# A change to a kernel

A Trainium2 kernel in raw Bass. Each change is traced through the code before it is run; then its result is given, and at the end why.

## The inputs

From the reference program:

~~~python
kernel_name = 'mk_gnn_preln_d4_gnn_r8_6fb394'
~~~

The reference program's inputs, by name, type and shape:

~~~text
x: float32 [6250, 96]
src: int32 [200000]
dst: int32 [200000]
edge_attr_32: float32 [200000, 32]
L0_gnn_W1_l: float32 [96, 96]
L0_gnn_b1: float32 [96]
L0_gnn_W1_r: float32 [96, 96]
L0_gnn_W2_l: float32 [96, 96]
L0_gnn_b2: float32 [96]
L0_gnn_W2_r: float32 [96, 96]
L1_gnn_W_self: float32 [96, 96]
L1_gnn_W_neigh: float32 [96, 96]
L1_gnn_b: float32 [96]
L2_gnn_W1_msg: float32 [96, 96]
L2_gnn_W1_edge: float32 [32, 96]
L2_gnn_W1_root: float32 [96, 96]
L2_gnn_b1: float32 [96]
L2_gnn_W2_msg: float32 [96, 96]
L2_gnn_W2_edge: float32 [32, 96]
L2_gnn_W2_root: float32 [96, 96]
L2_gnn_b2: float32 [96]
L3_gnn_W1: float32 [96, 96]
L3_gnn_b1: float32 [96]
L3_gnn_W2: float32 [96, 96]
L3_gnn_b2: float32 [96]
L3_gnn_gn1_w: float32 [96]
L3_gnn_gn1_b: float32 [96]
L3_gnn_gn1_a: float32 [96]
L3_gnn_gn2_w: float32 [96]
L3_gnn_gn2_b: float32 [96]
L3_gnn_gn2_a: float32 [96]
~~~

## The kernel

This version passes the check below. Parts that the changes do not touch are left out, as marked.

~~~python
from contextlib import ExitStack
import concourse.bass as bass
from concourse import mybir
P = 128
N, E, D, DE = 6250, 200000, 96, 32
TILES = -(-N // P)
NPAD = TILES * P
GROUP = 7
GROUPS = TILES // GROUP
HALF = 16
STEP = 2 * HALF
STEPS = -(-E // (P * STEP))
SLOTS = STEPS * STEP
TAIL = E - (P - 1) * SLOTS
MAIN, REST = 112, 15
QUAD = P // DE
BIG = 3.4028235e38
PAD_NODE = 8191
SRC_BITS = 13
WIN = 8
WINDOWS = NPAD // WIN
ROW = 32
ROWS = P * SLOTS // ROW
WIN_TILES = 3
WIN_ROWS = WIN_TILES * P // ROW
WIN_GROUP = 112
WIN_GROUPS = WINDOWS // WIN_GROUP
WIN_BLOCKS = TILES // WIN_GROUPS
QUARTER = 4
HOT_ROWS = QUARTER * WIN_TILES
CELLS = WIN * TILES
MAX_COUNT = 16.0
A_BUFS = 4
PARTS = 3
EPS = 1e-5
WEIGHTS = ["L0_gnn_W1_l", "L0_gnn_W1_r", "L0_gnn_W2_l", "L0_gnn_W2_r", "L1_gnn_W_self",
           "L1_gnn_W_neigh", "L2_gnn_W1_msg", "L2_gnn_W1_root", "L2_gnn_W2_msg",
           "L2_gnn_W2_root", "L3_gnn_W1", "L3_gnn_W2"]
BIASES = {"L0_gnn_W1_l": "L0_gnn_b1", "L0_gnn_W2_l": "L0_gnn_b2", "L1_gnn_W_self": "L1_gnn_b",
          "L2_gnn_W1_root": "L2_gnn_b1", "L2_gnn_W2_root": "L2_gnn_b2",
          "L3_gnn_W1": "L3_gnn_b1", "L3_gnn_W2": "L3_gnn_b2"}
NORMS = ["L3_gnn_gn1_w", "L3_gnn_gn1_b", "L3_gnn_gn1_a", "L3_gnn_gn2_w", "L3_gnn_gn2_b",
         "L3_gnn_gn2_a"]
STAGES = [
    ("setup",),
    ("norm",),
    ("edges", "h", "sum", "mean"),
    ("project", [("agg", "L0_gnn_W1_l"), ("h", "L0_gnn_W1_r")], "relu", "h2"),
    ("edges", "h2", "sum", "mean"),
    ("project", [("agg", "L0_gnn_W2_l"), ("h2", "L0_gnn_W2_r")], "add", "x"),
    ("norm",),
    ("edges", "h", "sum", "mean"),
    ("project", [("h", "L1_gnn_W_self"), ("agg", "L1_gnn_W_neigh")], "add", "x"),
    ("norm",),
    ("project", [("h", "L2_gnn_W1_msg")], "copy", "agg"),
    ("edges", "agg", "max", "some"),
    ("project", [("h", "L2_gnn_W1_root")], "leaky", "h2"),
    ("project", [("h2", "L2_gnn_W2_msg")], "copy", "agg"),
    ("edges", "agg", "max", "some"),
    ("project", [("h2", "L2_gnn_W2_root")], "leaky_add", "x"),
    ("norm",),
    ("edges", "h", "sum", "some"),
    ("project", [("agg", "L3_gnn_W1")], "copy", "agg2"),
    ("graphnorm", 0, "h", "h2"),
    ("edges", "h2", "sum", "some"),
    ("project", [("agg", "L3_gnn_W2")], "copy", "agg2"),
    ("graphnorm", 1, "h2", "x"),
]
def numbered():
    seen = {}
    for i, s in enumerate(STAGES):
        yield i, seen.get(s[0], 0), s
        seen[s[0]] = seen.get(s[0], 0) + 1
PASSES = [s for s in STAGES if s[0] == "edges"]
LOADS = 2 + len(WEIGHTS) + len(BIASES) + 2 * QUAD + len(NORMS)
class Chain:
    def __init__(self, engine, sem):
        self.engine, self.sem, self.n, self.reg, self.per = engine, sem, 0, None, 0
    def __call__(self, ins):
        self.n += 1
        ins.then_inc(self.sem, 1)
        self.engine.wait_ge(self.sem, self.n if self.reg is None else self.reg * self.per + self.n)
    def enter(self, reg, per, first=0):
        self.reg, self.per, self.at, self.first = reg, per, self.n, first
        self.n -= first * per
    def leave(self, trips):
        assert self.n == self.at + self.per - self.first * self.per
        self.n, self.reg = self.at + self.per * trips, None
def place(k):
    how = PASSES[k][2]
    return how, sum(s[2] == how for s in PASSES[:k])
def build(nc, a, out):
    f32, bf16, i32, f8 = mybir.dt.float32, mybir.dt.bfloat16, mybir.dt.int32, mybir.dt.float8e4
    ALU = mybir.AluOpType
    ACT = mybir.ActivationFunctionType
    AX = mybir.AxisListType
    with ExitStack() as ctx:
        def sb(name, shape, dt=f32):
            return ctx.enter_context(nc.sbuf_tensor(name, shape, dt))
        def sem(name):
            return ctx.enter_context(nc.semaphore(name))
        table = nc.dram_tensor("table", (NPAD, D), f32, kind="Internal").ap()
        running = nc.dram_tensor("running", (P * SLOTS, D), f32, kind="Internal").ap()
        keys = nc.dram_tensor("keys", (ROWS, ROW), i32, kind="Internal").ap()
        sample_rows = nc.dram_tensor("sample_rows", (P, SLOTS // ROW), f32, kind="Internal").ap()
        starts = nc.dram_tensor("starts", (NPAD + 1,), f32, kind="Internal").ap()
        adjacency = nc.dram_tensor("adjacency", (TILES, P, TILES * P // 2), bf16, kind="Internal").ap()
        edge_tail = nc.dram_tensor("edge_tail", (SLOTS, DE), f32, kind="Internal").ap()
        x = sb("x_sb", [P, TILES, D])
        h = sb("h_sb", [P, TILES, D])
        h2 = sb("h2_sb", [P, TILES, D])
        agg = sb("agg_sb", [P, TILES, D])
        tmp = sb("tmp_sb", [P, TILES, D])
        node_tile = {"x": x, "h": h, "h2": h2, "agg": agg, "agg2": tmp}
# ... lines 115 to 119 left out
        EDGE_WORDS, BLOCK_WORDS = 2 * HALF * (2 * D + DE), TILES * P // 4
# ... lines 121 to 125 left out
        parts = edge_buf[:, 0:TILES * PARTS * D // 2].bitcast(bf16).rearrange("p (t k f) -> p t k f", k=PARTS, f=D)
# ... lines 127 to 134 left out
        ident = sb("ident", [P, P])
# ... lines 136 to 188 left out
        end_i = sb("end_i", [P, TILES], i32)
        some = sb("some", [P, TILES])
        mean_scale = sb("mean_scale", [P, TILES])
        stat = sb("stat", [P, 2, TILES])
        prev_i = sb("prev_i", [P, 1], i32)
        col = sb("col", [P, 8])
        first_i = sb("first_i", [P, 1], i32)
# ... lines 196 to 198 left out
        w_all = sb("w_all", [D + 1, len(WEIGHTS), D])
        w_edge = sb("w_edge", [P, 2, QUAD, D])
        norm_p = sb("norm_p", [P, len(NORMS), D])
        node_stage = sb("node_stage", [P, 2, GROUP, D])
        nodeT = sb("nodeT", [D + 1, 2, GROUP, P])
        g_sum = sb("g_sum", [P, D])
        g_a = sb("g_a", [P, D])
        g_b = sb("g_b", [P, D])
        g_c = sb("g_c", [P, D])
        ps = ctx.enter_context(nc.psum_tensor("ps", [P, 8, 512], f32))
        ps_nodeT = [ps[0:D, 2 * i:2 * i + 2, :].rearrange("p b (t n) -> p (b t) n", n=P)[:, 0:GROUP, :]
                    for i in range(2)]
        ps_out = ps[:, 4:6, :].rearrange("p b (t n) -> p (b t) n", n=P)[:, 0:GROUP, 0:D]
        ps_outw = ps[:, 4:6, :].rearrange("p b (t n) -> p (b t) n", n=P)
        ps_eaT = [ps[:, i, :].rearrange("p (q n) -> p q n", n=P) for i in range(2)]
        ps_edge = ps[:, 2:6, 0:QUAD * D]
        ps_dec = ps[:, 0:2 * WIN_TILES, CELLS:CELLS + WIN_GROUP].rearrange("p (v k) n -> p v k n", v=2)
        ps_cells = ps[:, :, 0:CELLS].rearrange("p (b w) c -> p b w c", b=2)
        ps_bad = ps[:, 7, 0:1]
        ps_firsts = ps[:, 6, 0:P]
        ps_lastT = ps[0:D, 7, 0:P]
        ps_carry = ps[:, 7, 128:128 + D]
# ... lines 221 to 238 left out
        drained = sem("drained")
        std_in = sem("std_in")
        std_out = sem("std_out")
        sum_in = sem("sum_in")
        sum_out = sem("sum_out")
        def edge_set(name, passes):
            return dict(
                steps=sem(f"{name}_steps"),
                table_stored=sem(f"{name}_table_stored"),
                idx_ready=[sem(f"{name}_idx_ready{i}") for i in range(2)],
                gathered=[[sem(f"{name}_gathered{n}_{i}") for i in range(2)] for n in range(passes)],
                scanned=[sem(f"{name}_scanned{i}") for i in range(2)],
                stored=[sem(f"{name}_stored{i}") for i in range(2)],
                lastT_ready=sem(f"{name}_lastT_ready"),
                chain_ready=sem(f"{name}_chain_ready"),
                carry_ready=sem(f"{name}_carry_ready"),
                row_gathered=sem(f"{name}_row_gathered"),
                row_fixed=sem(f"{name}_row_fixed"),
                row_stored=sem(f"{name}_row_stored"),
                agg_gathered=sem(f"{name}_agg_gathered"))
        sets = {"sum": edge_set("sum", 5), "max": edge_set("max", 2)}
        ea_loaded = [sem(f"ea_loaded{i}") for i in range(2)]
        ea_turned = [sem(f"ea_turned{i}") for i in range(2)]
        eaT_ready = [sem(f"eaT_ready{i}") for i in range(2)]
        edge_ready = [sem(f"edge_ready{i}") for i in range(2)]
        edge_used = sem("edge_used")
        keys_made = sem("keys_made")
        keys_stored = sem("keys_stored")
        firsts_wide = sem("firsts_wide")
        firsts_turned = sem("firsts_turned")
# ... lines 269 to 284 left out
        bad_summed = sem("bad_summed")
        ok_ready = sem("ok_ready")
        dense_steps = sem("dense_steps")
        parts_ready = sem("parts_ready")
        a_loaded = [sem(f"a_loaded{i}") for i in range(A_BUFS)]
        a_used = [sem(f"a_used{i}") for i in range(A_BUFS)]
        acc_used = sem("acc_used")
        out_stored = sem("out_stored")
        marks = sem("marks")
        EDGE_PARTS = [(0, MAIN), (MAIN, P - 1), (P - 1, P)]
        def by_tile(v):
            return v.rearrange("(t p) f -> p t f", p=P)
# ... lines 297 to 300 left out
        LAST = TILES - 1
        LAST_N = N - LAST * P
# ... lines 303 to 305 left out
            def load_edges(to, v, done):
                for p0, p1 in EDGE_PARTS:
                    part = v[p0 * SLOTS:min(p1 * SLOTS, E)]
                    w = part.shape[0] // (p1 - p0)
                    sp.dma_start(to[p0:p1, 0:w], part.rearrange("(p s) -> p s", s=w)).then_inc(done, 16)
            def store_running(r, hf, q, n):
                sp.wait_ge(q["scanned"][hf], r + STEPS * n + 2)
                sp.dma_start(running_rows[:, bass.ds(r * (STEP * D) + hf * HALF * D, HALF * D)],
                             run[:, hf, :, :].rearrange("p s f -> p (s f)")).then_inc(q["stored"][hf], 16)
            def load_attributes(r, hf):
                at = bass.ds(r * (STEP * DE) + hf * HALF * DE, HALF * DE)
                for p0, p1 in EDGE_PARTS:
                    v = a["edge_attr_32"][p0 * SLOTS:p1 * SLOTS, :] if p1 < P else edge_tail
                    sp.dma_start(ea[p0:p1, hf, :, :].rearrange("p s f -> p (s f)"),
                                 v.rearrange("(p s) f -> p (s f)", s=SLOTS)[:, at]).then_inc(ea_loaded[hf], 16)
# ... lines 321 to 347 left out
            def store_blocks(first, end):
                with sp.Fori(first, end) as g:
                    for i in range(WIN_BLOCKS):
                        sp.wait_ge(cells_copied, g * (4 * WIN_BLOCKS) + 4 * i + 4 + 2)
                        sp.sem_inc(marks, 1)
                        sp.dma_start(adjacency[bass.ds(g * WIN_BLOCKS + i, 1), :, :].rearrange("a p n -> (a p) n"),
                                     block_stage[:, i, :, :].rearrange("p t n -> p (t n)").bitcast(bf16)
                                     ).then_inc(block_stored, 16)
                        sp.wait_ge(block_stored, g * (16 * WIN_BLOCKS) + 16 * i + 16)
                        sp.sem_inc(stage_free, 1)
# ... lines 358 to 405 left out
        def _(pool):
# ... lines 407 to 415 left out
            def gather(to, frm, idx, done):
                pool.indirect_dma_start(to, None, frm, bass.IndirectOffsetOnAxis(ap=idx, axis=0)
                                        ).then_inc(done, 16)
# ... lines 419 to 437 left out
            def edge_pass(q, n):
                with pool.Fori(0, STEPS) as r:
                    for hf in range(2):
                        pool.wait_ge(q["table_stored"], 16 * (n + 1))
                        pool.wait_ge(q["idx_ready"][hf], r + (STEPS + 1) * n + 1)
                        pool.wait_ge(q["scanned"][hf], r + STEPS * n + 1)
                        pool.sem_inc(marks, 1)
                        for s in range(HALF):
                            gather(msg[:, hf, s, :], table, idx_stage[:, hf, s:s + 1], q["gathered"][n][hf])
                for hf in range(2):
                    pool.wait_ge(q["stored"][hf], 16 * STEPS * (n + 1) + 16)
                gather(fix_row[:, :], running, first_i[:, :], q["row_gathered"])
                pool.wait_ge(q["row_fixed"], n + 1)
                pool.indirect_dma_start(running, bass.IndirectOffsetOnAxis(ap=first_i[:, :], axis=0),
                                        fixed[:, :], None).then_inc(q["row_stored"], 16)
                pool.wait_ge(q["row_stored"], 16 * (n + 1))
                for t in range(TILES):
                    gather(agg[:, t, :], running, end_i[:, t:t + 1], q["agg_gathered"])
            pool.wait_ge(ok_ready, 1)
            dense = pool.value_load(ok_i[0:1, 0:1], min_val=0, max_val=1)
            for i, k, stage in numbered():
# ... lines 459 to 467 left out
        def _(act):
            for s in (lhs_ready, *eaT_ready):
                act.sem_inc(s, 1)
            act.sem_inc(cells_copied, 2)
            def copy_keys(g):
                act.wait_ge(dec_turned, g + 1)
                for v in range(2):
                    at = bass.ds(g * (WIN_GROUP // QUARTER), WIN_GROUP // QUARTER)
                    act.copy(colsT[:, v, at, :, :].rearrange("p q j w -> p j q w"),
                             ps_dec[:, v, :, :].rearrange("p j (q w) -> p j q w", w=QUARTER)
                             ).then_inc(colsT_ready, 1)
            def copy_blocks(g):
                for i in range(WIN_BLOCKS):
                    act.wait_ge(stage_free, g * WIN_BLOCKS + i + 1)
                    for c in range(4):
                        cells = ps_cells[:, c % 2, :, :]
                        act.wait_ge(cells_ready, g * (4 * WIN_BLOCKS) + 4 * i + c + 3)
                        act.activation(junk[:, c % 2, :].rearrange("p (w c) -> p w c", c=CELLS), cells, ACT.Relu,
                                       bias=neg_max[:, :],
                                       accum_out=over[:, bass.ds(g * (4 * WIN_BLOCKS) + 4 * i + c, 1)])
                        act.copy(block_stage[:, i, :, c * 32:(c + 1) * 32].rearrange("p t (w d) -> p w d t", d=WIN),
                                 cells.rearrange("p w (d t) -> p w d t", t=TILES), saturate=False
                                 ).then_inc(cells_copied, 1)
            copy_keys(0)
            with act.Fori(0, WIN_GROUPS - 1) as g:
                copy_keys(g + 1)
                copy_blocks(g)
            copy_blocks(WIN_GROUPS - 1)
            roots = 0
            for i, k, stage in numbered():
                act.wait_ge(stage_done, i)
                if stage[0] in ("norm", "graphnorm"):
                    roots += 1
                    v = stat[:, 1, :] if stage[0] == "norm" else g_b[:, :]
                    act.wait_ge(std_in, roots)
                    act.activation(v, v, ACT.Sqrt).then_inc(std_out, 1)
                elif stage[0] == "project":
                    n = len(stage[1])
                    with act.Fori(0, GROUPS) as r:
                        act.wait_ge(transposed, r + GROUPS * k + 1)
                        for j, (name, _) in enumerate(stage[1]):
                            last = act.copy(node_stage[:, j, :, :],
                                            node_tile[name][:, bass.ds(r * GROUP, GROUP), :])
                        last.then_inc(staged, 1)
                        act.wait_ge(transposed, r + GROUPS * k + 2)
                        act.wait_ge(projected, r + GROUPS * k + 1)
                        for j in range(n):
                            last = act.copy(nodeT[0:D, j, :, :], ps_nodeT[j])
                        last.then_inc(lhs_ready, 1)
                elif stage[0] == "edges" and stage[2] == "max":
                    m = place(k)[1]
                    with act.Fori(0, STEPS) as r:
                        for hf in range(2):
                            act.wait_ge(ea_turned[hf], r + STEPS * m + 1)
                            act.wait_ge(edge_ready[hf], r + STEPS * m + 1)
                            act.copy(eaT[:, hf, :, :], ps_eaT[hf]).then_inc(eaT_ready[hf], 1)
        @block.tensor
        def _(pe):
            for s in (transposed, projected, *edge_ready, *a_used):
                pe.sem_inc(s, 1)
# ... lines 528 to 530 left out
            pe.wait_ge(firsts_wide, 1)
            pe.transpose(ps_firsts, firsts[:, :], ident[:, :]).then_inc(firsts_turned, 1)
            pe.wait_ge(wide_ready, 1)
            pe.transpose(ps_lastT, wide[:, :], ident[:, :]).then_inc(wideT_ready, 1)
# ... lines 535 to 562 left out
            pe.wait_ge(bad_ready, 1)
            pe.matmul(ps_bad, ones[:, :], bad[:, 0:1], start=True, stop=True).then_inc(bad_summed, 1)
            pe.wait_ge(ok_ready, 1)
            dense = pe.value_load(ok_i[0:1, 0:1], min_val=0, max_val=1)
            def dense_pass(n):
                pe.wait_ge(parts_ready, n + 1)
                with pe.Fori(0, GROUPS) as r:
                    for b in range(GROUP):
                        buf = b % A_BUFS
                        uses = len(range(buf, GROUP, A_BUFS))
                        pe.wait_ge(a_loaded[buf], r * (16 * uses) + 16 * (uses * GROUPS * n + b // A_BUFS + 1))
                        pe.wait_ge(acc_used, r * GROUP + TILES * n + b + 1)
                        pe.sem_inc(marks, 1)
                        for t in range(TILES):
                            last = pe.matmul(ps[:, b, 0:PARTS * D], a_buf[:, buf, t, :],
                                             parts[:, t, :, :].rearrange("p k f -> p (k f)"),
                                             start=(t == 0), stop=(t == TILES - 1))
                        last.then_inc(a_used[buf], 1)
            def mend(q, n):
                pe.wait_ge(q["scanned"][1], STEPS * (n + 1) + 1)
                pe.transpose(ps_lastT, run[:, 1, HALF - 1, :], ident[:, :]).then_inc(q["lastT_ready"], 1)
                pe.wait_ge(q["chain_ready"], n + 1)
                pe.transpose(ps_carry, chainT[:, 0:P], ident[0:D, 0:D]).then_inc(q["carry_ready"], 1)
            sums = 0
            for i, k, stage in numbered():
# ... lines 588 to 609 left out
                elif stage[0] == "edges":
# ... lines 611 to 616 left out
                    else:
                        with pe.Fori(0, STEPS) as r:
                            for hf in range(2):
# ... lines 620 to 625 left out
                                last.then_inc(ea_turned[hf], 1)
                                pe.wait_ge(eaT_ready[hf], r + STEPS * m + 2)
                                pe.wait_ge(edge_used, r * 2 + 2 * STEPS * m + hf + 1)
                                for g in range(HALF // QUAD):
                                    last = pe.matmul(ps_edge[:, g, :], eaT[:, hf, g, :],
                                                     w_edge[:, m, :, :].rearrange("p q f -> p (q f)"),
                                                     start=True, stop=True)
                                last.then_inc(edge_ready[hf], 1)
                        mend(sets[how], m)
        @block.vector
        def _(dve):
            chain = Chain(dve, dve_done)
# ... lines 638 to 642 left out
            dve.sem_inc(build_hot, 1)
            def end_stage(ins, i):
                ins.then_inc(stage_done, 1)
                dve.wait_ge(stage_done, i + 1)
            def over_tiles(v):
                return v.unsqueeze(1).to_broadcast([P, TILES, D])
            def over_features(v):
                return v.unsqueeze(2).to_broadcast([P, TILES, D])
            for v, value in ((src, 0), (dst_i, PAD_NODE), (prev_i, -1), (ones, 1.0),
                             (w_edge, 0.0), (w_all[D:D + 1, :, :], 0.0), (nodeT[D:D + 1, :, :, :], 1.0),
                             (chainT[:, 0:1], 0.0), (edge_buf, 0.0), (bad, 0.0), (neg_max, -MAX_COUNT), (keep[:, 0:1], 0.0)):
# ... lines 654 to 664 left out
            def below(near, table_row, v, rows):
                shape = [near.shape[0], near.shape[1], near.shape[2]]
                chain(dve.tensor_tensor(near, table_row, v.unsqueeze(2).to_broadcast(shape), ALU.is_lt))
                chain(dve.tensor_reduce(rows, near, AX.X, ALU.add))
            def find_partition(v, near, find):
                n, g = v.shape[0], v.shape[1]
                below(near, firsts[0:n, :].unsqueeze(1).to_broadcast([n, g, P]), v, find[0][:, :])
                chain(dve.tensor_scalar(find[0][:, :], find[0][:, :], -1.0, 0.0, ALU.add, ALU.max))
            def find_row(v, rows, find, idx):
                below(rows, rows, v, find[1][:, :])
                chain(dve.tensor_scalar(find[1][:, :], find[1][:, :], -1.0, 0.0, ALU.add, ALU.max))
                chain(dve.scalar_tensor_tensor(out=find[0][:, :], in0=find[0][:, :], scalar=float(SLOTS // ROW),
                                               in1=find[1][:, :], op0=ALU.mult, op1=ALU.add))
                dve.tensor_copy(idx[:, :], find[0][:, :]).then_inc(find_ready, 1)
            def count_below(v, rows_i, near, find):
                chain(dve.tensor_scalar(rows_i, rows_i, SRC_BITS, None, ALU.logical_shift_right))
                below(near, rows_i, v, find[1][:, :])
# ... lines 682 to 733 left out
            def one_hot(to, v, c):
                n = to.shape[2]
                shape = [P, HOT_ROWS, n // 2, 2]
                return dve.tensor_tensor(
                    to.rearrange("p m (n t) -> p m n t", t=2),
                    iota_c[:, 0:n].rearrange("p (n t) -> p n t", t=2).unsqueeze(1).to_broadcast(shape),
                    cols[:, v, c * HOT_ROWS:(c + 1) * HOT_ROWS, :].unsqueeze(2).to_broadcast(shape), ALU.is_equal)
# ... lines 741 to 781 left out
            chain(dve.tensor_reduce(bad[:, 1:2], over[:, :], AX.X, ALU.max))
            dve.tensor_tensor(bad[:, 0:1], bad[:, 0:1], bad[:, 1:2], ALU.max).then_inc(bad_ready, 1)
            dve.wait_ge(bad_summed, 1)
            dve.tensor_scalar(ok_i[:, :], ps_bad, 0.0, None, ALU.is_equal).then_inc(ok_ready, 1)
            dve.wait_ge(ok_ready, 1)
            dense = dve.value_load(ok_i[0:1, 0:1], min_val=0, max_val=1)
            end_stage(dve.tensor_copy(col[:, 7:8], col[:, 7:8]), 0)
            masks = [keep[:, :], crossT[:, :], join]
            def dense_pass(n, source, scale):
                step = dense_chain
                step(dve.tensor_copy(parts[:, :, 0, :], source[:, :, :]))
                step(dve.tensor_tensor(tmp[:, :, :], source[:, :, :], parts[:, :, 0, :], ALU.subtract))
                step(dve.tensor_copy(parts[:, :, 1, :], tmp[:, :, :]))
                dve.tensor_tensor(parts[:, :, 2, :], tmp[:, :, :], parts[:, :, 1, :], ALU.subtract
                                  ).then_inc(parts_ready, 1)
                with dve.Fori(0, GROUPS) as r:
                    step.enter(r, GROUP)
                    for b in range(GROUP):
                        buf = b % A_BUFS
                        uses = len(range(buf, GROUP, A_BUFS))
                        dve.wait_ge(a_used[buf], r * uses + uses * GROUPS * n + b // A_BUFS + 2)
                        dve.wait_ge(acc_used, r * GROUP + TILES * n + b + GROUP)
                        step(dve.tensor_reduce(part_sum[:, b % 2, :],
                                               ps[:, b, 0:PARTS * D].rearrange("p (k f) -> p f k", k=PARTS),
                                               AX.X, ALU.add))
                        dve.tensor_scalar(agg[:, bass.ds(r * GROUP + b, 1), :].rearrange("p t f -> p (t f)"),
                                          part_sum[:, b % 2, :], scale[:, bass.ds(r * GROUP + b, 1)], None, ALU.mult
                                          ).then_inc(acc_used, 1)
                    step.leave(GROUPS)
                dve.wait_ge(acc_used, TILES * (n + 1) + GROUP)
            def edge_pass(how, n, scale):
                q, step = sets[how], gather_chain[how]
                op0, op1 = (ALU.mult, ALU.add) if how == "sum" else (ALU.min, ALU.max)
                step(dve.memset(run[:, 1, HALF - 1, :], 0.0))
                for hf in range(2):
                    dve.tensor_copy(idx_stage[:, hf, :], src[:, hf * HALF:(hf + 1) * HALF]
                                    ).then_inc(q["idx_ready"][hf], 1)
                with dve.Fori(0, STEPS) as r:
                    step.enter(r, 2 * HALF)
                    for hf in range(2):
                        step(dve.tensor_copy(keep_stage[:, hf, :], keep[:, bass.ds(r * STEP + hf * HALF, HALF)]))
                        dve.wait_ge(q["gathered"][n][hf], r * (16 * HALF) + 16 * HALF)
                        dve.tensor_copy(idx_stage[:, hf, :], src[:, bass.ds(r * STEP + STEP + hf * HALF, HALF)]
                                        ).then_inc(q["idx_ready"][hf], 1)
                        if how == "max":
                            dve.wait_ge(edge_ready[hf], r + STEPS * n + 2)
                            v = msg[:, hf, :, :].rearrange("p (g q) f -> p g (q f)", q=QUAD)
                            dve.tensor_tensor(v, v, ps_edge, ALU.add).then_inc(edge_used, 1)
                            dve.wait_ge(edge_used, r * 2 + 2 * STEPS * n + hf + 2)
                        dve.wait_ge(q["stored"][hf], r * 16 + 16 * STEPS * n + 16)
                        prev = run[:, 1 - hf, HALF - 1, :]
                        for s in range(HALF):
                            last = dve.scalar_tensor_tensor(
                                out=run[:, hf, s, :], in0=prev, scalar=keep_stage[:, hf, s:s + 1],
                                in1=msg[:, hf, s, :], op0=op0, op1=op1)
                            prev = run[:, hf, s, :]
                            if s < HALF - 1:
                                step(last)
                        last.then_inc(q["scanned"][hf], 1)
                        dve.wait_ge(q["scanned"][hf], r + STEPS * n + 2)
                    step.leave(STEPS)
                dve.wait_ge(q["lastT_ready"], n + 1)
                dve.tensor_tensor_scan(chainT[:, 1:P + 1], crossT[:, :], ps_lastT, 0.0, op0, op1
                                       ).then_inc(q["chain_ready"], 1)
                dve.wait_ge(q["carry_ready"], n + 1)
                dve.wait_ge(q["row_gathered"], 16 * (n + 1))
                dve.scalar_tensor_tensor(out=fixed[:, :], in0=ps_carry, scalar=join, in1=fix_row[:, :],
                                         op0=op0, op1=op1).then_inc(q["row_fixed"], 1)
                dve.wait_ge(q["agg_gathered"], 16 * TILES * (n + 1))
                step(dve.tensor_tensor(agg[:, :, :], agg[:, :, :], over_features(scale[:, :]), ALU.mult))
            roots = sums = groups = 0
            for i, k, stage in numbered():
                if stage[0] == "norm":
                    roots += 1
                    m, v = stat[:, 0, :], stat[:, 1, :]
                    chain(dve.tensor_reduce(m, x[:, :, :], AX.X, ALU.add))
                    chain(dve.tensor_scalar(m, m, -1.0 / D, None, ALU.mult))
                    chain(dve.tensor_tensor(tmp[:, :, :], x[:, :, :], over_features(m), ALU.add))
                    chain(dve.tensor_tensor(h[:, :, :], tmp[:, :, :], tmp[:, :, :], ALU.mult))
                    chain(dve.tensor_reduce(v, h[:, :, :], AX.X, ALU.add))
                    dve.tensor_scalar(v, v, 1.0 / D, EPS, ALU.mult, ALU.add).then_inc(std_in, 1)
                    dve.wait_ge(std_out, roots)
                    chain(dve.reciprocal(v, v))
                    chain(dve.tensor_tensor(h[:, :, :], tmp[:, :, :], over_features(v), ALU.mult))
                    end_stage(dve.tensor_scalar(h[:, :, :], h[:, :, :], 0.0, None, ALU.max), i)
                elif stage[0] == "project":
                    _, _, how, to = stage
                    to = node_tile[to]
                    steps = {"relu": 0, "add": 0, "copy": 0, "leaky": 1, "leaky_add": 2}[how]
                    with dve.Fori(0, GROUPS) as r:
                        chain.enter(r, steps)
                        at = (slice(None), bass.ds(r * GROUP, GROUP), slice(None))
                        dve.wait_ge(projected, r + GROUPS * k + 2)
                        if how == "relu":
                            last = dve.tensor_scalar(to[at], ps_out, 0.0, None, ALU.max)
                        elif how == "add":
                            last = dve.tensor_tensor(to[at], to[at], ps_out, ALU.add)
                        elif how == "copy":
                            last = dve.tensor_copy(to[at], ps_out)
                        else:
                            chain(dve.tensor_tensor(tmp[at], agg[at], ps_out, ALU.add))
                            c = h2 if how == "leaky" else tmp
                            last = dve.scalar_tensor_tensor(out=c[at], in0=tmp[at], scalar=0.01, in1=tmp[at],
                                                            op0=ALU.mult, op1=ALU.max)
                            if how == "leaky_add":
                                chain(last)
                                last = dve.tensor_tensor(x[at], x[at], tmp[at], ALU.add)
                        last.then_inc(drained, 1)
                        chain.leave(GROUPS)
                    dve.wait_ge(drained, GROUPS * (k + 1) + 1)
                    end_stage(dve.tensor_copy(col[:, 7:8], col[:, 7:8]), i)
                elif stage[0] == "graphnorm":
                    _, which, identity, to = stage
                    w, b, scale = (norm_p[:, 3 * which + j, :] for j in range(3))
                    def mask_pads():
                        chain(dve.tensor_scalar(tmp[:, LAST, :], tmp[:, LAST, :], valid, None, ALU.mult))
                    def sum_nodes(v):
                        dve.tensor_reduce(g_sum[:, :], v[:, :, :].rearrange("p t f -> p f t"), AX.X,
                                          ALU.add).then_inc(sum_in, 1)
# ... lines 901 to 922 left out
                    if to == "x":
                        chain(last)
                        last = dve.tensor_tensor(x[:, :, :], x[:, :, :], h2[:, :, :], ALU.add)
                    end_stage(last, i)
                elif stage[0] == "edges":
                    how, n = place(k)
                    scale = {"mean": mean_scale, "some": some}[stage[3]]
                    if how == "sum":
                        with dve.If(dense):
                            dense_pass(n, node_tile[stage[1]], scale)
                        with dve.Else():
                            edge_pass(how, n, scale)
                    else:
# ... lines 936 to 944 left out
_INS = ["x", "src", "dst", "edge_attr_32", "L2_gnn_W1_edge", "L2_gnn_W2_edge"] + WEIGHTS + list(BIASES.values()) + NORMS
def kernel(**inputs):
# ... lines 947 to 951 left out
    for name in _INS:
        v = np.ascontiguousarray(inputs[name])
        arrays[f"in_{name}"] = v
        aps[name] = nc.dram_tensor(f"in_{name}", v.shape, mybir.dt.from_np(v.dtype), kind="ExternalInput").ap()
    out = nc.dram_tensor("out", (N, D), mybir.dt.float32, kind="ExternalOutput").ap()
# ... lines 957 to 960 left out
~~~

## The check

Each version is built for the chip and then run in the instruction-level simulator with its race detector on. The run must end, and the outputs must be finite and agree with the reference within bounds. A version can fail by a data race, a semaphore race, a deadlock, NaN or inf, wrong values, a read of memory that it has not written, or a refusal by the build. The simulator fills memory that was never written with NaN and refuses most reads of bytes that still belong to an earlier tile.

## Change 1, to the kernel above

~~~diff
--- before.py
+++ after.py
@@ -43,27 +43,23 @@
          "L3_gnn_gn2_a"]
 STAGES = [
     ("setup",),
-    ("norm",),
-    ("edges", "h", "sum", "mean"),
-    ("project", [("agg", "L0_gnn_W1_l"), ("h", "L0_gnn_W1_r")], "relu", "h2"),
-    ("edges", "h2", "sum", "mean"),
-    ("project", [("agg", "L0_gnn_W2_l"), ("h2", "L0_gnn_W2_r")], "add", "x"),
-    ("norm",),
-    ("edges", "h", "sum", "mean"),
-    ("project", [("h", "L1_gnn_W_self"), ("agg", "L1_gnn_W_neigh")], "add", "x"),
-    ("norm",),
-    ("project", [("h", "L2_gnn_W1_msg")], "copy", "agg"),
-    ("edges", "agg", "max", "some"),
-    ("project", [("h", "L2_gnn_W1_root")], "leaky", "h2"),
-    ("project", [("h2", "L2_gnn_W2_msg")], "copy", "agg"),
-    ("edges", "agg", "max", "some"),
-    ("project", [("h2", "L2_gnn_W2_root")], "leaky_add", "x"),
-    ("norm",),
-    ("edges", "h", "sum", "some"),
-    ("project", [("agg", "L3_gnn_W1")], "copy", "agg2"),
+    ("norm", "norm parts"),
+    ("edges", "h", "sum", "mean", None),
+    ("project", [("agg", "L0_gnn_W1_l"), ("h", "L0_gnn_W1_r")], "relu", "h2", "parts", None),
+    ("edges", "h2", "sum", "mean", None),
+    ("project", [("agg", "L0_gnn_W2_l"), ("h2", "L0_gnn_W2_r")], "add", "x", "norm parts", None),
+    ("edges", "h", "sum", "mean", None),
+    ("project", [("h", "L1_gnn_W_self"), ("agg", "L1_gnn_W_neigh")], "add", "x", "norm", None),
+    ("project", [("h", "L2_gnn_W1_msg")], "copy", "agg", "", None),
+    ("edges", "agg", "max", "some", ("h", "L2_gnn_W1_root", "h2")),
+    ("project", [("h2", "L2_gnn_W2_msg")], "copy", "agg", "", (0, "h2", "leaky")),
+    ("edges", "agg", "max", "some", ("h2", "L2_gnn_W2_root", "h")),
+    ("combine", (1, "h", "leaky_add"), "norm parts"),
+    ("edges", "h", "sum", "some", None),
+    ("project", [("agg", "L3_gnn_W1")], "copy", "agg2", "", None),
     ("graphnorm", 0, "h", "h2"),
-    ("edges", "h2", "sum", "some"),
-    ("project", [("agg", "L3_gnn_W2")], "copy", "agg2"),
+    ("edges", "h2", "sum", "some", None),
+    ("project", [("agg", "L3_gnn_W2")], "copy", "agg2", "", None),
     ("graphnorm", 1, "h2", "x"),
 ]
 def numbered():
@@ -189,7 +185,8 @@
         end_i = sb("end_i", [P, TILES], i32)
         some = sb("some", [P, TILES])
         mean_scale = sb("mean_scale", [P, TILES])
-        stat = sb("stat", [P, 2, TILES])
+        group_mean = sb("group_mean", [P, GROUP])
+        group_var = sb("group_var", [P, GROUP])
         prev_i = sb("prev_i", [P, 1], i32)
         col = sb("col", [P, 8])
         first_i = sb("first_i", [P, 1], i32)
@@ -214,6 +211,8 @@
         ps_edge = ps[:, 2:6, 0:QUAD * D]
         ps_dec = ps[:, 0:2 * WIN_TILES, CELLS:CELLS + WIN_GROUP].rearrange("p (v k) n -> p v k n", v=2)
         ps_cells = ps[:, :, 0:CELLS].rearrange("p (b w) c -> p b w c", b=2)
+        ps_rootT = ps[0:D, 6, 0:P]
+        ps_root = ps[:, 7, 384:384 + D]
         ps_bad = ps[:, 7, 0:1]
         ps_firsts = ps[:, 6, 0:P]
         ps_lastT = ps[0:D, 7, 0:P]
@@ -255,13 +254,19 @@
                 row_gathered=sem(f"{name}_row_gathered"),
                 row_fixed=sem(f"{name}_row_fixed"),
                 row_stored=sem(f"{name}_row_stored"),
-                agg_gathered=sem(f"{name}_agg_gathered"))
+                agg_gathered=[sem(f"{name}_agg_gathered{g}") for g in range(GROUPS)])
         sets = {"sum": edge_set("sum", 5), "max": edge_set("max", 2)}
         ea_loaded = [sem(f"ea_loaded{i}") for i in range(2)]
         ea_turned = [sem(f"ea_turned{i}") for i in range(2)]
         eaT_ready = [sem(f"eaT_ready{i}") for i in range(2)]
         edge_ready = [sem(f"edge_ready{i}") for i in range(2)]
         edge_used = sem("edge_used")
+        root_staged = sem("root_staged")
+        root_turned = sem("root_turned")
+        root_lhs_ready = sem("root_lhs_ready")
+        root_projected = sem("root_projected")
+        root_copied = sem("root_copied")
+        combined = sem("combined")
         keys_made = sem("keys_made")
         keys_stored = sem("keys_stored")
         firsts_wide = sem("firsts_wide")
@@ -285,7 +290,6 @@
         bad_summed = sem("bad_summed")
         ok_ready = sem("ok_ready")
         dense_steps = sem("dense_steps")
-        parts_ready = sem("parts_ready")
         a_loaded = [sem(f"a_loaded{i}") for i in range(A_BUFS)]
         a_used = [sem(f"a_used{i}") for i in range(A_BUFS)]
         acc_used = sem("acc_used")
@@ -452,7 +456,7 @@
                                         fixed[:, :], None).then_inc(q["row_stored"], 16)
                 pool.wait_ge(q["row_stored"], 16 * (n + 1))
                 for t in range(TILES):
-                    gather(agg[:, t, :], running, end_i[:, t:t + 1], q["agg_gathered"])
+                    gather(agg[:, t, :], running, end_i[:, t:t + 1], q["agg_gathered"][t // GROUP])
             pool.wait_ge(ok_ready, 1)
             dense = pool.value_load(ok_i[0:1, 0:1], min_val=0, max_val=1)
             for i, k, stage in numbered():
@@ -493,34 +497,63 @@
                 copy_keys(g + 1)
                 copy_blocks(g)
             copy_blocks(WIN_GROUPS - 1)
+            def group_root(r, before):
+                act.wait_ge(std_in, r + before + 1)
+                act.activation(group_var[:, :], group_var[:, :], ACT.Sqrt).then_inc(std_out, 1)
             roots = 0
             for i, k, stage in numbered():
                 act.wait_ge(stage_done, i)
-                if stage[0] in ("norm", "graphnorm"):
+                if stage[0] == "graphnorm":
+                    act.wait_ge(std_in, roots + 1)
+                    act.activation(g_b[:, :], g_b[:, :], ACT.Sqrt).then_inc(std_out, 1)
                     roots += 1
-                    v = stat[:, 1, :] if stage[0] == "norm" else g_b[:, :]
-                    act.wait_ge(std_in, roots)
-                    act.activation(v, v, ACT.Sqrt).then_inc(std_out, 1)
+                elif stage[0] in ("norm", "combine"):
+                    for r in range(GROUPS):
+                        group_root(r, roots)
+                    roots += GROUPS
                 elif stage[0] == "project":
-                    n = len(stage[1])
-                    with act.Fori(0, GROUPS) as r:
+                    n, norm, waits = len(stage[1]), "norm" in stage[4], stage[5] is not None
+                    def stage_group(r):
                         act.wait_ge(transposed, r + GROUPS * k + 1)
+                        if waits:
+                            act.wait_ge(combined, r + 1)
                         for j, (name, _) in enumerate(stage[1]):
                             last = act.copy(node_stage[:, j, :, :],
                                             node_tile[name][:, bass.ds(r * GROUP, GROUP), :])
                         last.then_inc(staged, 1)
+                    def copy_turned(r):
                         act.wait_ge(transposed, r + GROUPS * k + 2)
                         act.wait_ge(projected, r + GROUPS * k + 1)
                         for j in range(n):
                             last = act.copy(nodeT[0:D, j, :, :], ps_nodeT[j])
                         last.then_inc(lhs_ready, 1)
+                    stage_group(0)
+                    with act.Fori(0, GROUPS - 1) as r:
+                        copy_turned(r)
+                        stage_group(r + 1)
+                        if norm:
+                            group_root(r, roots)
+                    copy_turned(GROUPS - 1)
+                    if norm:
+                        group_root(GROUPS - 1, roots)
+                        roots += GROUPS
                 elif stage[0] == "edges" and stage[2] == "max":
                     m = place(k)[1]
+                    source, _, to = stage[4]
                     with act.Fori(0, STEPS) as r:
+                        act.copy(node_stage[:, 0, 0, :], node_tile[source][:, bass.ds(r, 1), :]
+                                 .rearrange("p t f -> p (t f)")).then_inc(root_staged, 1)
                         for hf in range(2):
                             act.wait_ge(ea_turned[hf], r + STEPS * m + 1)
                             act.wait_ge(edge_ready[hf], r + STEPS * m + 1)
                             act.copy(eaT[:, hf, :, :], ps_eaT[hf]).then_inc(eaT_ready[hf], 1)
+                            if hf == 0:
+                                act.wait_ge(root_turned, r + STEPS * m + 1)
+                                act.copy(nodeT[0:D, 0, 0, :], ps_rootT).then_inc(root_lhs_ready, 1)
+                            else:
+                                act.wait_ge(root_projected, r + STEPS * m + 1)
+                                act.copy(node_tile[to][:, bass.ds(r, 1), :].rearrange("p t f -> p (t f)"),
+                                         ps_root).then_inc(root_copied, 1)
         @block.tensor
         def _(pe):
             for s in (transposed, projected, *edge_ready, *a_used):
@@ -565,7 +598,6 @@
             pe.wait_ge(ok_ready, 1)
             dense = pe.value_load(ok_i[0:1, 0:1], min_val=0, max_val=1)
             def dense_pass(n):
-                pe.wait_ge(parts_ready, n + 1)
                 with pe.Fori(0, GROUPS) as r:
                     for b in range(GROUP):
                         buf = b % A_BUFS
@@ -631,6 +663,15 @@
                                                      w_edge[:, m, :, :].rearrange("p q f -> p (q f)"),
                                                      start=True, stop=True)
                                 last.then_inc(edge_ready[hf], 1)
+                                if hf == 0:
+                                    pe.wait_ge(root_staged, r + STEPS * m + 1)
+                                    pe.transpose(ps_rootT, node_stage[:, 0, 0, :], ident[:, :]
+                                                 ).then_inc(root_turned, 1)
+                                else:
+                                    pe.wait_ge(root_lhs_ready, r + STEPS * m + 1)
+                                    pe.matmul(ps_root, nodeT[:, 0, 0, :], w_all[:, WEIGHTS.index(stage[4][1]), :],
+                                              start=True, stop=True).then_inc(root_projected, 1)
+                        pe.wait_ge(root_copied, STEPS * (m + 1))
                         mend(sets[how], m)
         @block.vector
         def _(dve):
@@ -646,8 +687,6 @@
                 dve.wait_ge(stage_done, i + 1)
             def over_tiles(v):
                 return v.unsqueeze(1).to_broadcast([P, TILES, D])
-            def over_features(v):
-                return v.unsqueeze(2).to_broadcast([P, TILES, D])
             for v, value in ((src, 0), (dst_i, PAD_NODE), (prev_i, -1), (ones, 1.0),
                              (w_edge, 0.0), (w_all[D:D + 1, :, :], 0.0), (nodeT[D:D + 1, :, :, :], 1.0),
                              (chainT[:, 0:1], 0.0), (edge_buf, 0.0), (bad, 0.0), (neg_max, -MAX_COUNT), (keep[:, 0:1], 0.0)):
@@ -787,13 +826,8 @@
             dense = dve.value_load(ok_i[0:1, 0:1], min_val=0, max_val=1)
             end_stage(dve.tensor_copy(col[:, 7:8], col[:, 7:8]), 0)
             masks = [keep[:, :], crossT[:, :], join]
-            def dense_pass(n, source, scale):
+            def dense_pass(n, scale):
                 step = dense_chain
-                step(dve.tensor_copy(parts[:, :, 0, :], source[:, :, :]))
-                step(dve.tensor_tensor(tmp[:, :, :], source[:, :, :], parts[:, :, 0, :], ALU.subtract))
-                step(dve.tensor_copy(parts[:, :, 1, :], tmp[:, :, :]))
-                dve.tensor_tensor(parts[:, :, 2, :], tmp[:, :, :], parts[:, :, 1, :], ALU.subtract
-                                  ).then_inc(parts_ready, 1)
                 with dve.Fori(0, GROUPS) as r:
                     step.enter(r, GROUP)
                     for b in range(GROUP):
@@ -809,6 +843,11 @@
                                           ).then_inc(acc_used, 1)
                     step.leave(GROUPS)
                 dve.wait_ge(acc_used, TILES * (n + 1) + GROUP)
+            def take_group(q, n, g, scale, step):
+                dve.wait_ge(q["agg_gathered"][g], 16 * GROUP * (n + 1))
+                at = (slice(None), slice(g * GROUP, (g + 1) * GROUP), slice(None))
+                step(dve.tensor_tensor(agg[at], agg[at], scale[:, at[1]].unsqueeze(2).to_broadcast([P, GROUP, D]),
+                                       ALU.mult))
             def edge_pass(how, n, scale):
                 q, step = sets[how], gather_chain[how]
                 op0, op1 = (ALU.mult, ALU.add) if how == "sum" else (ALU.min, ALU.max)
@@ -847,47 +886,96 @@
                 dve.wait_ge(q["row_gathered"], 16 * (n + 1))
                 dve.scalar_tensor_tensor(out=fixed[:, :], in0=ps_carry, scalar=join, in1=fix_row[:, :],
                                          op0=op0, op1=op1).then_inc(q["row_fixed"], 1)
-                dve.wait_ge(q["agg_gathered"], 16 * TILES * (n + 1))
-                step(dve.tensor_tensor(agg[:, :, :], agg[:, :, :], over_features(scale[:, :]), ALU.mult))
-            roots = sums = groups = 0
+                if how == "sum":
+                    for g in range(GROUPS):
+                        take_group(q, n, g, scale, step)
+            def split(v, w, at):
+                chain(dve.tensor_copy(parts[:, at[1], 0, :], v[at]))
+                chain(dve.tensor_tensor(w[at], v[at], parts[:, at[1], 0, :], ALU.subtract))
+                chain(dve.tensor_copy(parts[:, at[1], 1, :], w[at]))
+                chain(dve.tensor_tensor(parts[:, at[1], 2, :], w[at], parts[:, at[1], 1, :], ALU.subtract))
+            STEPS_OF = {"": 0, "norm": 7, "parts": 4, "norm parts": 11}
+            def go_on(then, to, r, before):
+                at = (slice(None), bass.ds(r * GROUP, GROUP), slice(None))
+                shape = [P, GROUP, D]
+                if "norm" in then:
+                    m, v = group_mean[:, :], group_var[:, :]
+                    dve.sem_inc(marks, 1)
+                    chain(dve.tensor_reduce(m, x[at], AX.X, ALU.add))
+                    chain(dve.tensor_scalar(m, m, -1.0 / D, None, ALU.mult))
+                    chain(dve.tensor_tensor(tmp[at], x[at], m.unsqueeze(2).to_broadcast(shape), ALU.add))
+                    chain(dve.tensor_tensor(h[at], tmp[at], tmp[at], ALU.mult))
+                    dve.sem_inc(marks, 1)
+                    chain(dve.tensor_reduce(v, h[at], AX.X, ALU.add))
+                    dve.tensor_scalar(v, v, 1.0 / D, EPS, ALU.mult, ALU.add).then_inc(std_in, 1)
+                    dve.wait_ge(std_out, r + before + 1)
+                    chain(dve.reciprocal(v, v))
+                    chain(dve.scalar_tensor_tensor(out=h[at], in0=tmp[at], scalar=0.0,
+                                                   in1=v.unsqueeze(2).to_broadcast(shape),
+                                                   op0=ALU.max, op1=ALU.mult))
+                    to = h
+                if "parts" in then:
+                    split(to, tmp, at)
+            def combine(what, g):
+                n, base, how = what
+                at = (slice(None), slice(g * GROUP, (g + 1) * GROUP), slice(None))
+                base = node_tile[base]
+                take_group(sets["max"], n, g, some, chain)
+                chain(dve.tensor_tensor(tmp[at], agg[at], base[at], ALU.add))
+                c = base if how == "leaky" else tmp
+                last = dve.scalar_tensor_tensor(out=c[at], in0=tmp[at], scalar=0.01, in1=tmp[at],
+                                                op0=ALU.mult, op1=ALU.max)
+                if how == "leaky":
+                    last.then_inc(combined, 1)
+                else:
+                    chain(last)
+                    chain(dve.tensor_tensor(x[at], x[at], tmp[at], ALU.add))
+            roots = sums = 0
             for i, k, stage in numbered():
                 if stage[0] == "norm":
-                    roots += 1
-                    m, v = stat[:, 0, :], stat[:, 1, :]
-                    chain(dve.tensor_reduce(m, x[:, :, :], AX.X, ALU.add))
-                    chain(dve.tensor_scalar(m, m, -1.0 / D, None, ALU.mult))
-                    chain(dve.tensor_tensor(tmp[:, :, :], x[:, :, :], over_features(m), ALU.add))
-                    chain(dve.tensor_tensor(h[:, :, :], tmp[:, :, :], tmp[:, :, :], ALU.mult))
-                    chain(dve.tensor_reduce(v, h[:, :, :], AX.X, ALU.add))
-                    dve.tensor_scalar(v, v, 1.0 / D, EPS, ALU.mult, ALU.add).then_inc(std_in, 1)
-                    dve.wait_ge(std_out, roots)
-                    chain(dve.reciprocal(v, v))
-                    chain(dve.tensor_tensor(h[:, :, :], tmp[:, :, :], over_features(v), ALU.mult))
-                    end_stage(dve.tensor_scalar(h[:, :, :], h[:, :, :], 0.0, None, ALU.max), i)
+                    with dve.Fori(0, GROUPS) as r:
+                        chain.enter(r, STEPS_OF[stage[1]])
+                        go_on(stage[1], h, r, roots)
+                        chain.leave(GROUPS)
+                    roots += GROUPS
+                    end_stage(dve.tensor_copy(col[:, 7:8], col[:, 7:8]), i)
+                elif stage[0] == "combine":
+                    dve.wait_ge(root_copied, STEPS * (stage[1][0] + 1))
+                    for g in range(GROUPS):
+                        combine(stage[1], g)
+                        go_on(stage[2], h, g, roots)
+                    roots += GROUPS
+                    end_stage(dve.tensor_copy(col[:, 7:8], col[:, 7:8]), i)
                 elif stage[0] == "project":
-                    _, _, how, to = stage
+                    _, _, how, to, then, what = stage
                     to = node_tile[to]
-                    steps = {"relu": 0, "add": 0, "copy": 0, "leaky": 1, "leaky_add": 2}[how]
-                    with dve.Fori(0, GROUPS) as r:
-                        chain.enter(r, steps)
+                    def take_product(r):
                         at = (slice(None), bass.ds(r * GROUP, GROUP), slice(None))
                         dve.wait_ge(projected, r + GROUPS * k + 2)
                         if how == "relu":
                             last = dve.tensor_scalar(to[at], ps_out, 0.0, None, ALU.max)
                         elif how == "add":
                             last = dve.tensor_tensor(to[at], to[at], ps_out, ALU.add)
-                        elif how == "copy":
+                        else:
                             last = dve.tensor_copy(to[at], ps_out)
-                        else:
-                            chain(dve.tensor_tensor(tmp[at], agg[at], ps_out, ALU.add))
-                            c = h2 if how == "leaky" else tmp
-                            last = dve.scalar_tensor_tensor(out=c[at], in0=tmp[at], scalar=0.01, in1=tmp[at],
-                                                            op0=ALU.mult, op1=ALU.max)
-                            if how == "leaky_add":
-                                chain(last)
-                                last = dve.tensor_tensor(x[at], x[at], tmp[at], ALU.add)
                         last.then_inc(drained, 1)
-                        chain.leave(GROUPS)
+                        if then:
+                            dve.wait_ge(drained, r + GROUPS * k + 2)
+                            go_on(then, to, r, roots)
+                    if what:
+                        dve.wait_ge(root_copied, STEPS * (what[0] + 1))
+                        combine(what, 0)
+                        for g in range(GROUPS):
+                            if g + 1 < GROUPS:
+                                combine(what, g + 1)
+                            take_product(g)
+                    else:
+                        with dve.Fori(0, GROUPS) as r:
+                            chain.enter(r, STEPS_OF[then])
+                            take_product(r)
+                            chain.leave(GROUPS)
+                    if "norm" in then:
+                        roots += GROUPS
                     dve.wait_ge(drained, GROUPS * (k + 1) + 1)
                     end_stage(dve.tensor_copy(col[:, 7:8], col[:, 7:8]), i)
                 elif stage[0] == "graphnorm":
@@ -923,13 +1011,17 @@
                     if to == "x":
                         chain(last)
                         last = dve.tensor_tensor(x[:, :, :], x[:, :, :], h2[:, :, :], ALU.add)
+                    else:
+                        chain(last)
+                        split(h2, tmp, (slice(None),) * 3)
+                        last = dve.tensor_copy(col[:, 7:8], col[:, 7:8])
                     end_stage(last, i)
                 elif stage[0] == "edges":
                     how, n = place(k)
                     scale = {"mean": mean_scale, "some": some}[stage[3]]
                     if how == "sum":
                         with dve.If(dense):
-                            dense_pass(n, node_tile[stage[1]], scale)
+                            dense_pass(n, scale)
                         with dve.Else():
                             edge_pass(how, n, scale)
                     else:
~~~

### Trace

1. The hunks, in order.
- `STAGES`: norms fold into the preceding stages. Root projections move into the max passes. There is a new `combine` stage.
- `stat` becomes `group_mean`, `group_var`, each [128, 7].
- New PSUM views: `ps_rootT` (bank 6, partitions 0:96, columns 0:128) and `ps_root` (bank 7, columns 384:480).
- `agg_gathered` becomes 7 semaphores per set. Six new semaphores are added and `parts_ready` goes.
- Pool gather t increments `agg_gathered[t // 7]`.
- ACT: `group_root`, a pipelined project loop, three root copies per max trip.
- PE: drops the `parts_ready` wait, adds a root transpose and matmul, and waits on `root_copied` before `mend`.
- DVE: the split leaves `dense_pass`. New are `take_group`, `split`, `go_on`, `combine`, and a split after graphnorm 0.

2. Numbers. TILES = ceil(6250/128) = 49 and GROUPS = 7. STEPS = ceil(200000/4096) = 49, so root trip r addresses tile r = 0..48, all in range. SBUF shrinks slightly. Each edge set gains 6 semaphores, so the net growth is 12 + 6 − 1 = 17. The full total cannot be formed.

3. Chain counts. The norm part of `go_on` chains reduce, scalar, add, mult, reduce, reciprocal and the final `scalar_tensor_tensor`: 7. `split` chains 4, and together 11, matching `STEPS_OF`. The assertion in `leave` holds. `max(tmp, 0) * v` equals relu of the product, since `v` is positive.

4. Can `std_in`/`std_out` miscount? Stage 1: DVE trip r raises `std_in` to r+1, ACT waits for r+1, and DVE waits for `std_out >= r+1`. `roots` runs 7 after stage 1, 14 after stage 5, 21 after stage 7 and 28 after stage 12 on both engines. The next increment of `std_in` follows DVE's wait on `std_out`, so each count has one producer in flight. ACT's graphnorm waits for 29, then 30. The DVE graphnorm body is left out, so its `std_out` count is not checked.

5. Does the pipelined ACT project loop deadlock? The order is `stage_group(0)`, then `copy_turned(r)`, `stage_group(r+1)`, `group_root(r)`.
- `stage_group(r+1)` needs `transposed >= r+7k+2`, the count `copy_turned(r)` has just waited for. So the transposes have finished reading `node_stage`.
- `group_root(r)` needs DVE `take_product(r)`, which needs the matmul of group r, which needs `lhs_ready` from `copy_turned(r)`.
- No cycle arises. In stage 7, `go_on(r)` overwrites `h` of group r. ACT staged that group earlier, ordered by staged, transposed, lhs_ready, projected.
- The PE project lines are left out.

6. Is `parts` written before the dense pass reads it? `parts` aliases `edge_buf`. The splits sit in stages 1, 3, 5, 12 and 15, each directly before the sum passes 2, 4, 6, 13 and 16. The stage 12 split follows the second max pass. All split writes are chained and precede `end_stage`. PE lost its `parts_ready` wait, so the order now rests on PE's `stage_done` wait at the loop head, which is left out and is not judged here.

7. Stage 10, `combine` in the project. `combine(g)` writes `h2` and increments `combined` to g+1. ACT waits `combined >= r+1` before staging `h2`. `combined` is used in this stage alone, so no offset is needed. `take_product(g)` overwrites `agg` of group g, which `combine(g)` read through a chained add. `take_group` waits `agg_gathered[g] >= 112(n+1)`, the full count of 7 gathers. The root in `h2` is covered by `root_copied >= 49`. Stage 12 waits for 98 and reads `h`. These close.

8. Root pipeline, SBUF side. ACT trip r writes `node_stage[:, 0, 0, :]` and raises `root_staged` to r+49m+1. PE waits for that and transposes. ACT's trip r+1 rewrite follows its wait on `root_turned >= r+49m+1`. `nodeT[0:D, 0, 0, :]` is rewritten in trip r+1 after the trip r wait on `root_projected`. Row 96 of `nodeT` holds the ones from the setup loop, and all the PE operands are SBUF with K = 97. ACT reads PSUM legally.

9. Bank 6, `ps_rootT`. PE's transpose in trip r+1 comes after `pe.wait_ge(root_lhs_ready, r + STEPS * m + 1)` in trip r, which ACT's copy out of `ps_rootT` increments on completion. The overwrite is ordered. Banks 0, 1 and 2 to 5 hold `ps_eaT` and `ps_edge`, so they are disjoint from it.

10. Bank 7, `ps_root`. Does the matmul of trip r+1 wait for ACT's trip r copy out of `ps_root`? That copy increments `root_copied`. In the loop PE never waits on `root_copied`; the only wait is `STEPS * (m + 1)` after the loop.
- Trip 1, m = 0: the matmul waits `root_lhs_ready >= 2` and `eaT_ready[1] >= 3`. PE also saw `root_staged >= 2` and `eaT_ready[0] >= 3`.
- All four come from ACT instructions issued after the trip 0 `ps_root` copy: the staging copy, two `eaT` copies and the `nodeT` copy.
- ACT itself does not wait on `root_copied`.
- So the order rests on a later ACT instruction's completion implying that the earlier read is done.
- The Trainium skill, "PSUM — Partial Sum Buffer", calls ScalarE's queue strict FIFO and says attached increments fire on completion. "ScalarE: Activation LUTs" says back-to-back ACTIVATEs overlap by about 93 ns.
- The nearest signal, `root_staged`, is the adjacent instruction. `root_lhs_ready` is three copies on, behind semaphore waits on PE work. With an in-order queue, that copy starts long after the `ps_root` read has drained.
- The kernel's `last.then_inc(lhs_ready, 1)` after two copies uses the same in-order property. The same chain holds at r = 24 (`root_lhs_ready >= 25`) and r = 48.
- The suspicion closes, through `pe.wait_ge(root_lhs_ready, ...)`, less tightly than the others.

11. Bank 7 against `mend`. `ps_lastT` and `ps_carry` share the bank with `ps_root`. `pe.wait_ge(root_copied, STEPS * (m + 1))` puts the transposes after the last ACT read. DVE's reads of them follow `lastT_ready` and `carry_ready`. Every matmul there has `start=True`, so stale written-bits do no harm.

12. Stage ends without `take_group`. A max pass now ends after `row_fixed` while Pool still gathers into `agg`. Stage 10 and stage 12 touch `agg[g]` only after the per-group wait. Stage 13's Pool writes follow stage 12, which has taken all 7 groups. The SP table store for stage 11 reads `agg` after stage 10 ends, in lines left out. In stage 9 ACT reads `h` and writes `h2`, and in stage 11 reads `h2` and writes `h`; no printed line on another engine touches either then.

13. `tmp` as `agg2`. Stage 14 writes it with `then == ""`, so no `go_on` clobbers it. The graphnorm 0 split uses `tmp` as scratch after `chain(last)`. Stage 17 rewrites it before graphnorm 1.

14. Weighing. No printed line gives a certain fault. The riskiest new access is the rewrite of `ps_root` in bank 7, closed by `pe.wait_ge(root_lhs_ready, r + STEPS * m + 1)` through ACT's in-order queue. A race report there is the likeliest failure. The unchecked graphnorm count comes second. The version should pass.

Verdict before the run: it passes the check (chance of passing: 66 in 100).

### Result

The version passed the check.

## Why change 1 passed

A near version failed with a data race:

~~~text
PsumBankConflict: PSUM bank conflict (core 0): PE WRITE(ps) and the earlier Activation READ(ps) both use PSUM bank 7, partitions 0-31, and nothing orders them: the earlier instruction is Activation instruction #770 and engine PE is only synchronized with Activation instructions through #769.
Prior Instruction I-4041 : ACT TensorCopy out=[dt.float32@h2_sb_set:R[Activation_tmp_4042][[4704, 128], [1, 96]]] in=[dt.float32@ps_set+3968:[[4096, 128], [1, 96]]]  update:S[root_copied]++1
[cut]
~~~

From that version to this one:

~~~diff
--- before.py
+++ after.py
@@ -672,4 +672,5 @@
                                     pe.matmul(ps_root, nodeT[:, 0, 0, :], w_all[:, WEIGHTS.index(stage[4][1]), :],
                                               start=True, stop=True).then_inc(root_projected, 1)
+                        pe.wait_ge(root_copied, STEPS * (m + 1))
                         mend(sets[how], m)
         @block.vector
~~~

The exposed place is PSUM bank 7. The change adds `ps_root = ps[:, 7, 384:384 + D]` to the bank that already holds `ps_lastT` and `ps_carry`. The rule comes from the Trainium skill, "PSUM — Partial Sum Buffer": two engines collide on the same bank and 32-partition quadrant even at disjoint columns, so the guard goes by bank. The message agrees with it.

The message's earlier access is ACT's copy out of `ps_root`. Its offset 3968 = 7 × 512 + 384, it writes `h2_sb`, so it belongs to the first max pass, and it increments `root_copied`. The PE write is cut from the message; it is likely the `ps_lastT` transpose in `mend`.

That copy ends each ACT trip. In trips 0 to 47 the next bank 7 matmul waits on `root_lhs_ready`, raised by a later ACT copy, which covers it. After trip 48 PE's latest ACT signal is `eaT_ready[1]`, from the copy just before, which fits "through #769" against #770. Before its first transpose `mend` waits only on `scanned[1]`, from DVE.

`pe.wait_ge(root_copied, STEPS * (m + 1))` waits for 49, then 98, so the transposes follow the last read. Before the change no printed ACT line read bank 7 in a max pass. The chip was not run.

The trace in hindsight. The forecast was right. Step 11 decided it, naming the `root_copied` wait that the near version lacked. One detail was wrong: step 8's K = 97 holds for the root matmul, while the root transpose reads `node_stage` over 128 partitions. Step 14 ranked the in-loop rewrite of `ps_root` as riskiest, while the near run likely broke at the loop exit. The pass settles step 10's doubt for the checker only: a later ACT increment covers the earlier read. It also clears what rested on left-out lines: the semaphore total (step 2), the graphnorm `std_out` count (step 4), PE's project lines (step 5), PE's stage wait in place of `parts_ready` (step 6, if the run took the dense branch, which is not shown) and the table store (step 12).

To carry over. When a new PSUM view shares a bank with older views and its read is covered only by the next trip's semaphore, check the last trip. The first write by another engine to that bank after the loop needs a wait that covers the read, such as one on the read's increment.
